# A change to a kernel

A Trainium2 kernel in raw Bass. Each change is traced through the code before it is run; then its result is given, and at the end why.

## The inputs

From the reference program:

~~~python
kernel_name = 'mk_xattn_ffn_d2_seqx_r4_1d6c0f'
~~~

The reference program's inputs, by name, type and shape:

~~~text
x: float32 [16, 128, 256]
ctx_1024: float32 [16, 128, 256]
fside_Bx16xSxS2_0: float32 [16, 16, 128, 128]
fside_SxS2_0: float32 [128, 128]
mask_BxS2_bf0: bool [16, 128]
mask_SxS2_bk0: bool [128, 128]
L0_xattn_Wq: float32 [256, 256]
L0_xattn_bq: float32 [256]
L0_xattn_Wk: float32 [256, 256]
L0_xattn_bk: float32 [256]
L0_xattn_Wv: float32 [256, 256]
L0_xattn_bv: float32 [256]
L0_xattn_Wo: float32 [256, 256]
L0_xattn_bo: float32 [256]
L0_ffn_gate_w: float32 [14, 256]
L0_ffn_w1: float32 [14, 256, 512]
L0_ffn_b1: float32 [14, 512]
L0_ffn_w2: float32 [14, 512, 256]
L0_ffn_b2: float32 [14, 256]
L1_xattn_Wq: float32 [256, 256]
L1_xattn_Wk: float32 [256, 256]
L1_xattn_Wv: float32 [256, 256]
L1_xattn_Wo: float32 [256, 256]
L1_ffn_Wfc_s: float32 [256, 1024]
L1_ffn_bfc_s: float32 [1024]
L1_ffn_Wproj_s: float32 [1024, 256]
L1_ffn_bproj_s: float32 [256]
L1_ffn_Wr: float32 [256, 8]
L1_ffn_Wfc: float32 [8, 256, 1024]
L1_ffn_bfc: float32 [8, 1024]
L1_ffn_Wproj: float32 [8, 1024, 256]
L1_ffn_bproj: float32 [8, 256]
~~~

## The kernel

This version passes the check below. Parts that the changes do not touch are left out, as marked.

~~~python
from contextlib import ExitStack
import concourse.bass as bass
from concourse import mybir
F32 = mybir.dt.float32
I32 = mybir.dt.int32
U32 = mybir.dt.uint32
U8 = mybir.dt.uint8
ALU = mybir.AluOpType
ACT = mybir.ActivationFunctionType
AX = mybir.AxisListType
P = 128
B = 16
D = 256
DC = D // P
H = 16
HD = D // H
HG = 4
NG = H // HG
VW = 2 * HD
# ... lines 20 to 27 left out
        self.layer, self.E, self.F, self.w1, self.w2, self.b2, self.act = layer, experts, hidden, w1, w2, b2, act
# ... lines 29 to 32 left out
def build(nc, a, out):
    with ExitStack() as top:
        top.enter_context(nc.allow_non_contiguous_dma(reason="small tables of the router"))
        names, phase_sems = [0], []
        def sem(name):
            names[0] += 1
            phase_sems.append(nc.alloc_semaphore(f"{name}_{names[0]}"))
            return phase_sems[-1]
# ... lines 41 to 44 left out
        def alloc(stack):
            def sb(name, shape, dt=F32):
                names[0] += 1
                return stack.enter_context(nc.sbuf_tensor(f"{name}_{names[0]}", shape, dt))
            return sb
        sb = alloc(top)
        c = {}
        c["X"] = sb("X", [P, B, D])
        c["Hn"] = sb("Hn", [P, B, D])
        c["ST"] = sb("ST", [P, B, 6])
# ... lines 55 to 58 left out
        for layer, experts_ in ((0, 14), (1, 8)):
            c[f"LG{layer}"] = sb(f"LG{layer}", [P, B, experts_])
        c["ident"] = sb("ident", [P, P])
        c["before"] = sb("before", [P, P])
        c["ones"] = sb("ones", [P, P])
        c["vecT0"] = sb("vecT0", [P, 60])
        c["vecT1"] = sb("vecT1", [P, 72])
        c["bqs"] = sb("bqs", [P, DC])
        c["bv"] = sb("bv", [P, D])
        c["bo"] = sb("bo", [P, D])
        c["gT0"] = sb("gT0", [P, DC, 14])
        c["gT1"] = sb("gT1", [P, DC, 8])
        c["hmask"] = sb("hmask", [P, 8])
# ... lines 72 to 77 stand in the diff
        with ExitStack() as keep:
            c["zeros"] = alloc(keep)("zeros", [P, D])
            c["slots_zeroed"] = nc.alloc_semaphore("slots_zeroed")
            c["WT"] = alloc(keep)("WT", [P, 8, DC, D])
            setup(nc, sem, alloc, a, c)
            end_phase()
            attention(nc, sem, alloc, a, c, 0)
            end_phase()
            c["base"] = alloc(keep)("base", [P, B, D])
            r = table(nc, alloc(keep), moe0)
            with ExitStack() as held:
# ... lines 89 to 95 stand in the diff
            attention(nc, sem, alloc, a, c, 1, r)
            end_phase()
        r = table(nc, alloc(top), moe1)
        w = expert_weights(nc, alloc(top), moe1)
        route(nc, sem, alloc, a, c, moe1, r, w)
        end_phase()
        shared_expert(nc, sem, alloc, c, moe1, r, 0)
        end_phase()
        experts(nc, sem, alloc, c, moe1, r, w)
        end_phase()
        shared_expert(nc, sem, alloc, c, moe1, r, 1, out)
        end_phase()
def setup(nc, sem, alloc, a, c):
    with ExitStack() as stack:
        sb = alloc(stack)
        wst = sb("wst", [P, 8, DC, D])
# ... lines 112 to 116 left out
        bank = [stack.enter_context(nc.psum_tensor(f"setup_bank{i}", [P, 512], F32)) for i in range(8)]
        loaded_x = [sem(f"loaded_x{q}") for q in range(4)]
        loaded_w, loaded_small = sem("loaded_w"), sem("loaded_small")
        var_ready, root_ready, ln_step = sem("var_ready"), sem("root_ready"), sem("ln_step")
        made, ident_ready, transposed, evacuated, step = (
            sem("made"), sem("ident_ready"), sem("transposed"), sem("evacuated"), sem("dve_step"))
        mats = [a[f"L{l}_xattn_{w}"] for l in range(2) for w in ("Wq", "Wk", "Wv", "Wo")]
# ... lines 124 to 134 stand in the diff
                (vec0[0:2], a["L0_xattn_bq"].rearrange("(c p) -> c p", p=P)),
                (vec0[2:4], a["L0_xattn_bk"].rearrange("(c p) -> c p", p=P)),
                (vec0[4:60], a["L0_ffn_b1"].rearrange("e (c p) -> (e c) p", p=P)),
                (vec1[0:64], a["L1_ffn_bfc"].rearrange("e (c p) -> (e c) p", p=P)),
                (vec1[64:72], a["L1_ffn_bfc_s"].rearrange("(c p) -> c p", p=P)),
                (gst[:], a["L0_ffn_gate_w"]),
                (c["gT1"][:], a["L1_ffn_Wr"].rearrange("(c p) e -> p c e", p=P)),
                (c["bv"][:], bcast(a["L0_xattn_bv"].rearrange("(o d) -> o d", o=1), [P, D])),
                (c["bo"][:], bcast(a["L0_xattn_bo"].rearrange("(o d) -> o d", o=1), [P, D])),
                (m1u[:], a["mask_SxS2_bk0"]),
# ... lines 145 to 150 stand in the diff
            pool.memset(c["ident"][:], 0.0)
            pool.memset(c["before"][:], 0.0)
# ... lines 153 to 160 left out
            pool.affine_select(out=c["hmask"][:], in_=c["hmask"][:], compare_op=ALU.is_ge, fill=0.0,
                               base=0, pattern=[[-HD, 8]], channel_multiplier=1).then_inc(made, 1)
            pool.wait_ge(made, 2)
            pool.affine_select(out=c["hmask"][:], in_=c["hmask"][:], compare_op=ALU.is_ge, fill=0.0,
                               base=HD - 1, pattern=[[HD, 8]], channel_multiplier=-1).then_inc(made, 1)
            ln_root(c, pool, var_ready, root_ready)
        @block.tensor
        def _(pe):
            pe.wait_ge(ident_ready, 1)
            pe.wait_ge(loaded_w, 16 * len(mats))
            for m in range(8):
                if m >= 5:
                    pe.wait_ge(evacuated, m - 4)
# ... lines 174 to 179 left out
            pe.transpose(bank[5][:, 0:60], vec0[:], c["ident"][0:60, 0:60]).then_inc(transposed, 1)
            pe.transpose(bank[6][:, 0:72], vec1[:], c["ident"][0:72, 0:72]).then_inc(transposed, 1)
            for ci in range(DC):
                last = pe.transpose(bank[7][:, ci * 14:(ci + 1) * 14], gst[:, ci * P:(ci + 1) * P],
                                    c["ident"][0:14, 0:14])
# ... lines 185 to 193 stand in the diff
            dve.wait_ge(transposed, 10)
            dve.tensor_copy(c["vecT1"][:], bank[6][:, 0:72])
            dve.wait_ge(transposed, 11)
            dve.tensor_copy(c["gT0"][:].rearrange("p c e -> p (c e)"), bank[7][:, 0:DC * 14])
            dve.wait_ge(loaded_small, 16 * 10)
            dve.tensor_copy(m1f[:], m1u[:]).then_inc(step, 1)
# ... lines 200 to 210 stand in the diff
        last = dve.bn_aggr(c["MV"][:, b], c["ST"][:, b])
    last.then_inc(step, 1)
    dve.wait_ge(step, B + 1)
    dve.tensor_scalar(c["nmr"][:], c["MV"][:, :, 1], EPS, None, ALU.add).then_inc(var_ready, 1)
    dve.wait_ge(root_ready, 1)
    dve.scalar_tensor_tensor(c["nmr"][:], c["MV"][:, :, 0], -1.0, c["rstd"][:], ALU.mult, ALU.mult).then_inc(step, 1)
    dve.wait_ge(step, B + 2)
def ln_root(c, pool, var_ready, root_ready):
    pool.wait_ge(var_ready, 1)
    pool.tensor_tensor(c["rstd"][:], c["nmr"][:], c["mhalf"][:], ALU.pow).then_inc(root_ready, 1)
def attention(nc, sem, alloc, a, c, layer, r=None):
    E = (14, 8)[layer]
# ... lines 223 to 231 stand in the diff
        vaug = [sb(f"vaug{i}", [P, H, VW]) for i in two]
        U = sb("U", [P, H, P])
        E_ = sb("E", [P, H, P])
        ET = sb("ET", [P, H, P])
        mx = [sb(f"mx{i}", [P, H]) for i in two]
        nmx = [sb(f"nmx{i}", [P, H]) for i in two]
# ... lines 238 to 248 left out
        hb = [sb(f"hb{i}", [P, D]) for i in two]
        hT = sb("hT", [P, DC, P])
# ... lines 251 to 256 stand in the diff
            amh = sb("amh", [P, P])
        else:
            y = [[sb(f"y{i}_{j}", [P, D]) for j in two] for i in range(4)]
# ... lines 260 to 262 left out
            rsa = [sb(f"rsa{i}", [P, 1]) for i in two]
            nma = [sb(f"nma{i}", [P, 1]) for i in two]
# ... lines 265 to 270 stand in the diff
        xn_ready = sem("xn_ready")
        bias_ready = sem("bias_ready")
        in_done = sem("in_done")
        xcT_ready = sem("xcT_ready")
        qk_done, v_done = sem("qk_done"), sem("v_done")
        qkT_ready = sem("qkT_ready")
        kblk_ready = sem("kblk_ready")
        v_ready = sem("v_ready")
# ... lines 279 to 284 left out
        o_done = sem("o_done")
# ... lines 286 to 291 left out
        xo_step = sem("xo_step")
# ... lines 293 to 313 left out
        block = stack.enter_context(nc.Block())
# ... lines 315 to 322 left out
        def next_k(b, par, k):
            return k + par
        @block.sync
        def _(sp):
            if layer == 0:
                pad = a["mask_BxS2_bf0"].rearrange("b s -> (b s)").rearrange("(o n) -> o n", o=1)
# ... lines 329 to 338 stand in the diff
                        heads = slice(8 * half, 8 * half + 8)
                        sp.dma_start(fs[par][:, heads], a["fside_Bx16xSxS2_0"][b].rearrange("h t s -> t h s")[:, heads]
                                     ).then_inc(fs_loaded[par], 16)
                    if isinstance(b, int) and b < 4:
                        slots = c["xg"].shape[0] // P
                        some = slice(b * slots // 4, (b + 1) * slots // 4)
                        sp.dma_start(c["xg"].rearrange("(p r) d -> p r d", p=P)[:, some],
                                     bcast(c["zeros"][:].rearrange("p (r d) -> p r d", r=1),
                                           [P, some.stop - some.start, D])).then_inc(c["slots_zeroed"], 16)
            tiles(sp, tile)
        @block.gpsimd
        def _(pool):
            if layer == 0:
                for i in two:
                    pool.memset(vaug[i][:], 1.0).then_inc(vones_ready, 1)
                pool.wait_ge(amb_ready, 1)
            def bias(b, par, k):
# ... lines 356 to 361 left out
            def tile(b, par, k):
                if layer == 0 and upto(b, B - 2):
                    bias(b + 1, 1 - par, next_k(b, par, k))
                if after(b, 2):
                    root(b - 2, par)
# ... lines 367 to 376 left out
            def add_moe(b):
# ... lines 378 to 382 left out
                pool.tensor_tensor(y1[:], y1[:], c["base"][:, b], ALU.add).then_inc(moe_step, 1)
                pool.wait_ge(moe_step, MOE_STEPS * (b - LEAD) + 3)
                pool.tensor_tensor(y1[:], y1[:], y2[:], ALU.add).then_inc(moe_step, 1)
# ... lines 386 to 388 left out
                pool.tensor_tensor(c["X"][:, b], c["X"][:, b], y1[:], ALU.add).then_inc(moe_step, 1)
# ... lines 390 to 392 left out
            if layer == 0:
                bias(0, 0, 0)
                tiles(pool, tile)
# ... lines 396 to 403 stand in the diff
                for b in range(4, 8):
                    fetch(b)
# ... lines 406 to 415 left out
            root(B - 1, 1)
        @block.tensor
# ... lines 418 to 433 stand in the diff
                if after(b, 1):
# ... lines 435 to 441 stand in the diff
                                             w[:, ci, co * P:(co + 1) * P], xcT[par][:, j * DC + ci],
                                             start=(ci == 0), stop=(ci == DC - 1))
                last.then_inc(qk_done, 1)
            def project_v(b, par):
                if after(b, 1):
                    pe.wait_ge(v_ready, b)
                if after(b, 3):
                    pe.wait_ge(xo_step, 2 * (b - 3) + 1)
                for ci in range(DC):
                    last = pe.matmul(V[:, 0:D], xcT[par][:, DC + ci], wv[:, ci], start=(ci == 0), stop=(ci == DC - 1))
                last.then_inc(v_done, 1)
            def scores(b, par, g):
                if g == 0:
                    pe.wait_ge(qkT_ready, b + 1)
                if g % 2 == 0:
                    pe.wait_ge(kblk_ready, DC * b + (g // 2 + 1))
                if after(b, 1) or g >= 2:
                    pe.wait_ge(mx_ready, NG * b + g - 1)
                ch, lo = g // 2, (g % 2) * HG
# ... lines 461 to 463 left out
            def turn_e(b, g):
                pe.wait_ge(e_ready, NG * b + g + 1)
                if after(b, 1) or g >= 2:
                    pe.wait_ge(eT_ready, NG * b + g - 1)
# ... lines 468 to 476 stand in the diff
                for j in range(HG):
                    last = pe.matmul(O[VW * j:VW * j + VW, g * P:(g + 1) * P], vaug[par][:, HG * g + j],
                                     ET[:, HG * g + j], start=True, stop=True)
                last.then_inc(o_done, 1)
            def turn_back(b):
                pe.wait_ge(oT_ready, b + 1)
                if upto(b, B - 3):
                    pe.wait_ge(xcT_ready, b + 3)
# ... lines 485 to 489 left out
            def turn_out(b):
                pe.wait_ge(on_ready, b + 1)
                if upto(b, B - 3):
                    pe.wait_ge(qkT_ready, b + 3)
                if after(b, 1):
                    pe.wait_ge(onT_ready, b)
                for i in range(DC):
                    last = pe.transpose(QK[:, i * P:(i + 1) * P], on[:, i * P:(i + 1) * P], c["ident"][:])
# ... lines 498 to 504 stand in the diff
                for ci in range(DC):
                    last = pe.matmul(V[:, 0:D], onT[:, ci], wo[:, ci], start=(ci == 0), stop=(ci == DC - 1))
# ... lines 507 to 514 stand in the diff
                    last = pe.transpose(V[:, D + i * P:D + (i + 1) * P], hb[par][:, i * P:(i + 1) * P],
                                        c["ident"][:])
# ... lines 517 to 522 left out
            def tile(b, par, k):
                nxt = upto(b, B - 2)
# ... lines 525 to 544 left out
                if after(b, 1):
                    outputs(b - 1, 1 - par, 3)
                if after(b, 2):
# ... lines 548 to 561 stand in the diff
            turn_out(B - 2)
            turn_e(B - 1, 3)
            outputs(B - 1, 1, 2)
            turn_h(B - 3, 1)
            outputs(B - 1, 1, 3)
# ... lines 567 to 575 left out
        @block.scalar
        def _(act):
            def qk_out(b, par):
# ... lines 579 to 593 stand in the diff
                if after(b, 1):
                    act.wait_ge(et_done, NG * (b - 1) + g + 1)
                for h in range(HG * g, HG * g + HG):
                    last = act.activation(E_[:, h], U[:, h], ACT.Exp, bias=nmx[par][:, h:h + 1], scale=twice)
                last.then_inc(e_ready, 1)
            def et_out(b, g):
                act.wait_ge(et_done, NG * b + g + 1)
                if after(b, 1):
                    act.wait_ge(o_done, NG * (b - 1) + g + 1)
                act.activation(ET[:, HG * g:HG * g + HG].rearrange("p h t -> p (h t)"), TE[g % 2][:],
                               ACT.Copy).then_inc(eT_ready, 1)
            def o_out(b):
                act.wait_ge(o_done, NG * b + NG)
                if after(b, 1):
                    act.wait_ge(ob_done, b)
                act.activation(oT[:].rearrange("p g t -> p (g t)"), O[:], ACT.Copy).then_inc(oT_ready, 1)
            def hT_out(b):
# ... lines 611 to 613 left out
                act.activation(hT[:].rearrange("p c t -> p (c t)"), V[:, D:2 * D], ACT.Copy).then_inc(hT_ready, 1)
            def keep_h(b, par):
                act.wait_ge(h_ready, b + 1)
                act.activation(c["Hn"][:, b], hb[par][:], ACT.Copy).then_inc(h_kept, 1)
# ... lines 618 to 648 left out
        def _(dve):
            def mask():
# ... lines 651 to 654 left out
                dve.tensor_tensor(amb[:], amb[:], bcast(amh[:].rearrange("p (o s) -> p o s", o=1), [P, B, P]),
                                  ALU.add).then_inc(amb_ready, 1)
            def normed(b, par):
                if after(b, 2):
                    dve.wait_ge(in_done, b - 1)
# ... lines 660 to 667 left out
                dve.tensor_scalar(xn[par][:], c["X"][:, b], scale_, shift, ALU.mult, ALU.add).then_inc(xn_ready, 1)
            def lead(b):
# ... lines 670 to 679 left out
                dve.tensor_tensor(x, x, y1[:], ALU.add).then_inc(lead_step, 1)
                dve.wait_ge(lead_step, 4 * b + 4)
            def stats_ahead(b, par):
# ... lines 683 to 685 left out
                dve.bn_stats(sta[:], c["X"][:, b]).then_inc(sta_ready, 1)
# ... lines 687 to 689 left out
                dve.wait_ge(sta_ready, 2 * b + 2)
                dve.tensor_scalar(vea[par][:], mva[par][:, 1:2], EPS, None, ALU.add).then_inc(vea_ready, 1)
# ... lines 692 to 702 stand in the diff
                                  bcast(kT[par][:, ch:ch + 1], [P, 8, P]),
                                  bcast(c["hmask"][:].rearrange("p (h o) -> p h o", o=1), [P, 8, P]), ALU.mult
                                  ).then_inc(kblk_ready, 1)
            def v_out(b, par):
# ... lines 707 to 719 stand in the diff
                    dve.wait_ge(bias_ready, b + 1)
                if after(b, 1):
                    dve.wait_ge(e_ready, NG * (b - 1) + g + 1)
# ... lines 723 to 729 left out
                dve.wait_ge(mx_step, NG * b + g + 1)
                dve.tensor_scalar(nmx[par][:, HG * g:HG * g + HG], mx[par][:, HG * g:HG * g + HG], -twice, None,
                                  ALU.mult).then_inc(mx_ready, 1)
            def divide(b):
# ... lines 734 to 737 left out
                dve.reciprocal(rz[:], ob[:, :, HD]).then_inc(rz_step, 1)
# ... lines 739 to 745 left out
            def turned(b):
# ... lines 747 to 749 left out
                dve.tensor_copy(onT[:].rearrange("p c t -> p (c t)"), QK[:, 0:D]).then_inc(onT_ready, 1)
            def projected(b):
                dve.wait_ge(wo_done, b + 1)
                if layer == 0:
                    dve.tensor_tensor(xo[:], V[:, 0:D], c["bo"][:], ALU.add).then_inc(xo_step, 1)
                else:
                    dve.tensor_copy(xo[:], V[:, 0:D]).then_inc(xo_step, 1)
            def residual(b, par):
                dve.wait_ge(xo_step, 2 * b + 1)
                dve.tensor_tensor(c["X"][:, b], c["X"][:, b], xo[:], ALU.add).then_inc(xo_step, 1)
                dve.wait_ge(xo_step, 2 * b + 2)
                dve.memset(gate[:], 0.0)
                dve.bn_stats(st[:], c["X"][:, b]).then_inc(x_ready, 1)
# ... lines 763 to 770 left out
                dve.tensor_scalar(ve[par][:], mv[par][:, 1:2], EPS, None, ALU.add).then_inc(ve_ready, 1)
# ... lines 772 to 779 left out
                dve.tensor_scalar(hb[par][:], c["X"][:, b], rs[par][:], nm[par][:], ALU.mult, ALU.add
                                  ).then_inc(h_ready, 1)
            def logits_out(b):
                dve.wait_ge(lg_done, b + 1)
                dve.tensor_copy(LG[:, b], V[:, 0:E]).then_inc(lg_ready, 1)
            def tile(b, par, k):
                nxt = upto(b, B - 2)
                if after(b, 2):
                    divide(b - 2)
# ... lines 789 to 795 stand in the diff
                    in_out(b + 1, 1 - par)
                maxima(b, par, 1)
                k_out(b, par, 1)
                if upto(b, B - 3):
                    normed(b + 2, par)
                if layer == 1 and upto(b, B - 4):
                    stats_ahead(b + 3, 1 - par)
                if after(b, 3):
# ... lines 804 to 810 stand in the diff
                if after(b, 2):
                    residual(b - 2, par)
            if layer == 1:
# ... lines 814 to 816 left out
            if layer == 0:
                mask()
            if layer == 1:
# ... lines 820 to 831 stand in the diff
            layer_norm(B - 3, 1)
# ... lines 833 to 845 left out
def after(b, n):
    return not isinstance(b, int) or b >= n
def upto(b, n):
    return not isinstance(b, int) or b <= n
def paired(eng, n, step, first=2):
    turns = (n - first - 2) // 2
    for i in range(first):
        step(i, i % 2, i // 2)
    with eng.Fori(0, turns) as i:
        step(i * 2 + first, 0, i + first // 2)
        step(i * 2 + first + 1, 1, i + first // 2)
    for i in range(first + 2 * turns, n):
        step(i, i % 2, i // 2)
def table(nc, keep, moe):
    E, S, layer = moe.E, moe.slots, moe.layer
# ... lines 861 to 871 left out
def expert_weights(nc, keep, moe):
    return {
        "w1": keep("w1", [P, moe.E * DC * moe.F]),
        "w2": keep("w2", [P, moe.E * moe.FC * D]),
        "loaded": nc.alloc_semaphore(f"weights_loaded{moe.layer}"),
    }
def route(nc, sem, alloc, a, c, moe, r, w):
    E, S, layer = moe.E, moe.slots, moe.layer
    with ExitStack() as stack:
        sb = alloc(stack)
        two = range(2)
# ... lines 883 to 904 left out
        bank = [stack.enter_context(nc.psum_tensor(f"route{layer}_bank{i}", [P, 512], F32)) for i in two]
# ... lines 906 to 910 left out
        block = stack.enter_context(nc.Block())
        @block.sync
        def _(sp):
            sp.dma_start(r["b2"][0:E], moe.b2).then_inc(kept_loaded, 16)
            if layer == 1:
                sp.dma_start(r["b2"][E:E + 1], a["L1_ffn_bproj_s"].rearrange("(o d) -> o d", o=1)
                             ).then_inc(kept_loaded, 16)
                sp.dma_start(r["w1_shared"][:], a["L1_ffn_Wfc_s"].rearrange("(c p) f -> p c f", p=P)
                             ).then_inc(kept_loaded, 16)
                sp.dma_start(r["w2_shared"][:], a["L1_ffn_Wproj_s"].rearrange("(c p) d -> p c d", p=P)
                             ).then_inc(kept_loaded, 16)
            for e in range(E):
                sp.dma_start(w["w1"][:, e * DC * moe.F:(e + 1) * DC * moe.F].rearrange("p (c f) -> p c f", c=DC),
                             moe.w1[e].rearrange("(c p) f -> p c f", p=P)).then_inc(w["loaded"], 16)
                sp.dma_start(w["w2"][:, e * moe.FC * D:(e + 1) * moe.FC * D].rearrange("p (c d) -> p c d", d=D),
                             moe.w2[e].rearrange("(c p) d -> p c d", p=P)).then_inc(w["loaded"], 16)
            sp.wait_ge(kept_loaded, 16 * (1 + 3 * layer))
        @block.scalar
        def _(act):
            act.wait_ge(diff_ready, 1)
            act.activation(e2[:], diff[:], ACT.Exp).then_inc(e2_ready, 1)
        @block.tensor
        def _(pe):
            pe.wait_ge(both_ready, 1)
            m = both[:].rearrange("p b e -> p (b e)")
            pe.matmul(bank[0][:, 0:B * E], c["before"][:], m, start=True, stop=True)
            pe.matmul(bank[1][:, 0:B * E], c["ones"][:], m, start=True, stop=True).then_inc(ranks_done, 1)
        @block.gpsimd
        def _(pool):
            pool.iota(iota_e[:], [[1, E]], base=0, channel_multiplier=0, allow_small_or_imprecise_dtypes=True)
            pool.iota(iota_b[:], [[P, B]], base=0, channel_multiplier=0, allow_small_or_imprecise_dtypes=True)
            pool.iota(iota_s[:], [[1, S]], base=0, channel_multiplier=0, allow_small_or_imprecise_dtypes=True
                      ).then_inc(iotas_ready, 1)
        @block.vector
        def _(dve):
# ... lines 946 to 977 left out
            src, to = pre, cnt
            link(dve.tensor_copy(src[:, 1:B + 1].rearrange("p b e -> p (b e)"), bank[1][:, 0:B * E]))
            for d in (1, 2, 4, 8):
                dve.tensor_copy(to[:, 1:d + 1], src[:, 1:d + 1])
                link(dve.tensor_tensor(to[:, d + 1:], src[:, d + 1:], src[:, 1:B + 1 - d], ALU.add))
                src, to = to, src
# ... lines 984 to 1004 left out
def shared_expert(nc, sem, alloc, c, moe, r, half, out=None):
    FC, E = moe.FC, moe.E
# ... lines 1007 to 1009 left out
    with ExitStack() as stack:
        sb = alloc(stack)
        two = range(2)
# ... lines 1013 to 1017 left out
        bank = [stack.enter_context(nc.psum_tensor(f"shared{half}_bank{i}", [P, 512], F32)) for i in range(8)]
        T, HB, Y = bank[0:2], bank[2:6], bank[6:8]
        ones_ready = sem("ones_ready")
# ... lines 1021 to 1033 left out
        block = stack.enter_context(nc.Block())
        @block.sync
        def _(sp):
            if half == 1:
                def store(b, par, k):
                    sp.wait_ge(routed_added, b + 1)
                    sp.dma_start(out[b], c["X"][:, b]).then_inc(stored, 16)
                paired(sp, B, store)
                sp.wait_ge(stored, 16 * B)
        @block.gpsimd
        def _(pool):
# ... lines 1045 to 1071 left out
        def _(pe):
# ... lines 1073 to 1098 left out
            def tile(n, par, k):
                if upto(n, HALF - 2):
                    up(n + 1, 1 - par)
                if upto(n, HALF - 3):
                    turn(n + 2, par)
                down(n, par)
# ... lines 1105 to 1110 left out
        def _(act):
            def tile(n, par, k):
                if after(n, 2):
                    act.wait_ge(y_done, n - 1)
                for f in range(FC):
                    act.wait_ge(hid_done, FC * n + f + 1)
                    act.activation(hid[par][:, f], HB[f % 4][:, 0:P], moe.act, bias=c["vecT1"][:, 64 + f:65 + f]
                                   ).then_inc(hid_ready, 1)
            paired(act, HALF, tile)
        @block.vector
        def _(dve):
# ... lines 1122 to 1132 left out
                dve.scalar_tensor_tensor(c["X"][:, b], y[buf][0][:], w[0], c["X"][:, b], ALU.mult, ALU.add
                                         ).then_inc(routed_step, 1)
                dve.wait_ge(routed_step, b + 1)
                dve.scalar_tensor_tensor(c["X"][:, b], y[buf][1][:], w[1], c["X"][:, b], ALU.mult, ALU.add
                                         ).then_inc(routed_added, 1)
            def tile(n, par, k):
                if half == 1:
                    add_routed(n * 2, 2 * par, k)
                if upto(n, HALF - 3):
                    in_out(n + 2, par)
                dve.wait_ge(y_done, n + 1)
                dve.tensor_tensor(c["X"][:, n + lo], c["X"][:, n + lo], Y[par][:, 0:D], ALU.add).then_inc(y_added, 1)
                dve.wait_ge(y_added, n + 1)
                if half == 1:
                    add_routed(n * 2 + 1, 2 * par + 1, k)
# ... lines 1148 to 1150 left out
def experts(nc, sem, alloc, c, moe, r, w):
# ... lines 1152 to 1154 left out
    with ExitStack() as stack:
        sb = alloc(stack)
        two = range(2)
# ... lines 1158 to 1162 left out
        bank = [stack.enter_context(nc.psum_tensor(f"experts{moe.layer}_bank{i}", [P, 512], F32)) for i in range(8)]
# ... lines 1164 to 1173 left out
        block = stack.enter_context(nc.Block())
        @block.sync
        def _(sp):
            def get(n, par, k):
                if after(n, 2):
                    sp.wait_ge(xT_done, n - 1)
                sp.dma_start(rows[par][:], row_block(c["xg"], n)).then_inc(rows_loaded[par], 16)
            paired(sp, n_slots, get)
        @block.gpsimd
        def _(pool):
            def store(n, par, k):
                pool.wait_ge(y_ready, n + 1)
                pool.dma_start(row_block(c["yg"], n), yb[par][:]).then_inc(y_stored[par], 16)
            paired(pool, n_slots, store)
            for i in two:
                pool.wait_ge(y_stored[i], 16 * ((n_slots + 1 - i) // 2))
        @block.tensor
        def _(pe):
# ... lines 1192 to 1234 left out
        def _(act):
            def slot(n, par, k):
                e = act.value_load(r["expert"][0:1, at(n)], min_val=0, max_val=E - 1)
                if after(n, 2):
                    act.wait_ge(y_done, n - 1)
                for f in range(FC):
                    if moe.layer == 0:
                        bias = c["vecT0"][:, bass.ds(e * FC + (4 + f), 1)]
                    else:
                        bias = c["vecT1"][:, bass.ds(e * FC + f, 1)]
                    act.wait_ge(hid_done, FC * n + f + 1)
                    act.activation(hid[par][:, f], HB[f % 4][:, 0:P], moe.act, bias=bias).then_inc(hid_ready, 1)
            paired(act, n_slots, slot)
        @block.vector
        def _(dve):
# ... lines 1250 to 1254 left out
            def bring_w1(n, par):
                e = dve.value_load(r["expert"][0:1, at(n)], min_val=0, max_val=E - 1)
                for q in range(NP):
                    if after(n, 2) or NP * n + q >= 2:
                        dve.wait_ge(hid_done, n * FC + CF * (q - 1))
                    of = w["w1"][:, bass.ds(e * (DC * moe.F), DC * moe.F)].rearrange("p (c f) -> p c f", c=DC)
# ... lines 1261 to 1273 left out
            bring_w1(0, 0)
            bring_w1(1, 1)
# ... lines 1276 to 1297 stand in the diff
            for b in range(B):
                send_rows(pool, c, r, b, rows_sent)
# ... lines 1300 to 1335 stand in the diff
    import concourse.bacc as _bacc
    from concourse import mybir as _mybir
# ... lines 1338 to 1348 left out
~~~

## The check

Each version is built for the chip and then run in the instruction-level simulator with its race detector on. The run must end, and the outputs must be finite and agree with the reference within bounds. A version can fail by a data race, a semaphore race, a deadlock, NaN or inf, wrong values, a read of memory that it has not written, or a refusal by the build. The simulator fills memory that was never written with NaN and refuses most reads of bytes that still belong to an earlier tile.

## Change 1, to the kernel above

~~~diff
--- before.py
+++ after.py
@@ -72,6 +72,8 @@
         c["M1"] = sb("M1", [P, P])
         c["rowany"] = sb("rowany", [P, 1])
         c["xg"] = nc.dram_tensor("slot_rows", (max_slots(14) * P, D), F32, kind="Internal").ap()
+        c["k1"] = nc.dram_tensor("layer1_k", (B, P, D), F32, kind="Internal").ap()
+        c["v1"] = nc.dram_tensor("layer1_v", (B, P, H * VW), F32, kind="Internal").ap()
         c["yg"] = nc.dram_tensor("slot_outputs", (max_slots(14) * P, D), F32, kind="Internal").ap()
         moe0 = Moe(0, 14, 512, a["L0_ffn_w1"], a["L0_ffn_w2"], a["L0_ffn_b2"], ACT.Gelu)
         moe1 = Moe(1, 8, 1024, a["L1_ffn_Wfc"], a["L1_ffn_Wproj"], a["L1_ffn_bproj"], ACT.Gelu_apprx_tanh)
@@ -89,7 +91,7 @@
                 w = expert_weights(nc, alloc(held), moe0)
                 route(nc, sem, alloc, a, c, moe0, r, w)
                 end_phase()
-                dispatch(nc, sem, alloc, c, moe0, r)
+                dispatch(nc, sem, alloc, a, c, moe0, r)
                 end_phase()
                 experts(nc, sem, alloc, c, moe0, r, w)
                 end_phase()
@@ -124,11 +126,11 @@
         block = stack.enter_context(nc.Block())
         @block.sync
         def _(sp):
-            for m, w in enumerate(mats):
-                sp.dma_start(wst[:, m], w.rearrange("(c p) i -> p c i", p=P)).then_inc(loaded_w, 16)
             for q in range(4):
                 some = slice(q * B // 4, (q + 1) * B // 4)
                 sp.dma_start(c["X"][:, some], a["x"].rearrange("b t d -> t b d")[:, some]).then_inc(loaded_x[q], 16)
+            for m, w in enumerate(mats):
+                sp.dma_start(wst[:, m], w.rearrange("(c p) i -> p c i", p=P)).then_inc(loaded_w, 16)
         @block.scalar
         def _(act):
             small = [
@@ -145,6 +147,10 @@
             ]
             for to, of in small:
                 act.dma_start(to, of).then_inc(loaded_small, 16)
+            for m in range(8):
+                act.wait_ge(transposed, m + 1)
+                act.activation(c["WT"][:, m].rearrange("p c o -> p (c o)"), bank[m % 5][:], ACT.Copy
+                               ).then_inc(evacuated, 1)
         @block.gpsimd
         def _(pool):
             pool.memset(c["zeros"][:], 0.0)
@@ -185,9 +191,11 @@
             last.then_inc(transposed, 1)
         @block.vector
         def _(dve):
-            for m in range(8):
-                dve.wait_ge(transposed, m + 1)
-                dve.tensor_copy(c["WT"][:, m].rearrange("p c o -> p (c o)"), bank[m % 5][:]).then_inc(evacuated, 1)
+            for b in range(B):
+                if b % (B // 4) == 0:
+                    dve.wait_ge(loaded_x[b // (B // 4)], 16)
+                dve.bn_stats(c["ST"][:, b], c["X"][:, b]).then_inc(ln_step, 1)
+            ln_scales(c, dve, var_ready, root_ready, ln_step)
             dve.wait_ge(transposed, 9)
             dve.tensor_copy(c["vecT0"][:], bank[5][:, 0:60])
             dve.tensor_scalar(c["bqs"][:], bank[5][:, 0:DC], 0.5 * HD ** -0.5, None, ALU.mult)
@@ -200,11 +208,6 @@
             dve.wait_ge(step, 1)
             dve.tensor_scalar(c["M1"][:], m1f[:], 1.0e9, -1.0e9, ALU.mult, ALU.add)
             dve.tensor_reduce(c["rowany"][:], m1f[:], AX.X, ALU.max)
-            for b in range(B):
-                if b % (B // 4) == 0:
-                    dve.wait_ge(loaded_x[b // (B // 4)], 16)
-                dve.bn_stats(c["ST"][:, b], c["X"][:, b]).then_inc(ln_step, 1)
-            ln_scales(c, dve, var_ready, root_ready, ln_step)
 def ln_scales(c, dve, var_ready, root_ready, step):
     dve.wait_ge(step, B)
     for b in range(B):
@@ -223,9 +226,9 @@
     with ExitStack() as stack:
         sb = alloc(stack)
         two = range(2)
-        ctx_sb = [sb(f"ctx{i}", [P, D]) for i in two]
+        IC = (2 * DC, DC)[layer]
         xn = [sb(f"xn{i}", [P, D]) for i in two]
-        xcT = [sb(f"xcT{i}", [P, 2 * DC, P]) for i in two]
+        xcT = [sb(f"xcT{i}", [P, IC, P]) for i in two]
         qT = [sb(f"qT{i}", [P, DC, P]) for i in two]
         kT = [sb(f"kT{i}", [P, DC, P]) for i in two]
         kblk = [sb(f"kblk{i}", [P, DC, 8, P]) for i in two]
@@ -251,6 +254,7 @@
         bank = [stack.enter_context(nc.psum_tensor(f"attn{layer}_bank{i}", [P, 512], F32)) for i in range(8)]
         IN, QK, V, S, TE, O = bank[0], bank[1], bank[2], bank[3:5], bank[5:7], bank[7]
         if layer == 0:
+            ctx_sb = [sb(f"ctx{i}", [P, D]) for i in two]
             fs = [sb(f"fs{i}", [P, H, P]) for i in two]
             amb = sb("amb", [P, B, P])
             padu = sb("padu", [P, B, P], U8)
@@ -265,6 +269,7 @@
         wq, wk, wv, wo = (c["WT"][:, 4 * layer + i] for i in range(4))
         scale, twice = (0.5 * HD ** -0.5, 2.0) if layer == 0 else (HD ** -0.5, 1.0)
         ctx_loaded = [sem(f"ctx_loaded{i}") for i in two]
+        kv_loaded = [sem(f"kv_loaded{i}") for i in two]
         fs_loaded = [sem(f"fs_loaded{i}") for i in two]
         small_loaded, amh_ready = sem("small_loaded"), sem("amh_ready")
         amb_ready, vones_ready = sem("amb_ready"), sem("vones_ready")
@@ -329,10 +334,18 @@
                 sp.dma_start(padu[:].rearrange("p b s -> p (b s)"), bcast(pad, [P, B * P])).then_inc(small_loaded, 16)
                 sp.dma_start(amh[:], a["fside_SxS2_0"]).then_inc(small_loaded, 16)
             def tile(b, par, k):
-                if after(b, 2):
-                    sp.wait_ge(in_done, b - 1)
-                sp.dma_start(ctx_sb[par][:], a["ctx_1024"][b]).then_inc(ctx_loaded[par], 16)
-                if layer == 0:
+                if layer == 1:
+                    if after(b, 2):
+                        sp.wait_ge(kblk_ready, DC * (b - 1))
+                    sp.dma_start(kT[par][:].rearrange("p c s -> p (c s)"), c["k1"][b]).then_inc(kv_loaded[par], 16)
+                    if after(b, 2):
+                        sp.wait_ge(o_done, NG * (b - 1))
+                    sp.dma_start(vaug[par][:].rearrange("p h w -> p (h w)"), c["v1"][b]
+                                 ).then_inc(kv_loaded[par], 16)
+                else:
+                    if after(b, 2):
+                        sp.wait_ge(in_done, b - 1)
+                    sp.dma_start(ctx_sb[par][:], a["ctx_1024"][b]).then_inc(ctx_loaded[par], 16)
                     if after(b, 2):
                         sp.wait_ge(mx_ready, NG * (b - 1))
                     for half in two:
@@ -396,8 +409,6 @@
             else:
                 for b in range(4):
                     fetch(b)
-                for i in two:
-                    pool.memset(vaug[i][:], 1.0).then_inc(vones_ready, 1)
                 for b in range(LEAD):
                     root_ahead(b)
                 add_moe(LEAD)
@@ -418,16 +429,18 @@
         def _(pe):
             def bring(b, par, k):
                 pe.wait_ge(xn_ready, b + 1)
-                pe.wait_ge(ctx_loaded[par], 16 * k + 16)
+                if layer == 0:
+                    pe.wait_ge(ctx_loaded[par], 16 * k + 16)
                 if after(b, 3):
                     pe.wait_ge(on_ready, b - 2)
                 if after(b, 1):
                     pe.wait_ge(xcT_ready, b)
                 for i in range(DC):
-                    pe.transpose(IN[:, i * P:(i + 1) * P], xn[par][:, i * P:(i + 1) * P], c["ident"][:])
-                for i in range(DC):
-                    last = pe.transpose(IN[:, (DC + i) * P:(DC + i + 1) * P], ctx_sb[par][:, i * P:(i + 1) * P],
-                                        c["ident"][:])
+                    last = pe.transpose(IN[:, i * P:(i + 1) * P], xn[par][:, i * P:(i + 1) * P], c["ident"][:])
+                if layer == 0:
+                    for i in range(DC):
+                        last = pe.transpose(IN[:, (DC + i) * P:(DC + i + 1) * P],
+                                            ctx_sb[par][:, i * P:(i + 1) * P], c["ident"][:])
                 last.then_inc(in_done, 1)
             def project_qk(b, par):
                 pe.wait_ge(xcT_ready, b + 1)
@@ -435,7 +448,7 @@
                     pe.wait_ge(qkT_ready, b)
                 if after(b, 3):
                     pe.wait_ge(onT_ready, b - 2)
-                for j, w in enumerate((wq, wk)):
+                for j, w in enumerate((wq, wk)[:2 - layer]):
                     for co in range(DC):
                         for ci in range(DC):
                             last = pe.matmul(QK[:, (j * DC + co) * P:(j * DC + co + 1) * P],
@@ -468,9 +481,12 @@
                 for j in range(HG):
                     last = pe.transpose(TE[g % 2][:, j * P:(j + 1) * P], E_[:, HG * g + j], c["ident"][:])
                 last.then_inc(et_done, 1)
-            def outputs(b, par, g):
+            def outputs(b, par, g, k=None):
                 if g == 0:
-                    pe.wait_ge(v_ready, b + 1)
+                    if layer == 0:
+                        pe.wait_ge(v_ready, b + 1)
+                    else:
+                        pe.wait_ge(kv_loaded[par], 32 * k + 32)
                     if after(b, 1):
                         pe.wait_ge(oT_ready, b)
                 pe.wait_ge(eT_ready, NG * b + g + 1)
@@ -498,7 +514,7 @@
                 last.then_inc(onT_done, 1)
             def project_out(b):
                 pe.wait_ge(onT_ready, b + 1)
-                if upto(b, B - 3):
+                if upto(b, B - 3) and layer == 0:
                     pe.wait_ge(v_ready, b + 3)
                 if after(b, 1):
                     pe.wait_ge(lg_ready, b)
@@ -507,8 +523,10 @@
                 last.then_inc(wo_done, 1)
             def turn_h(b, par):
                 pe.wait_ge(h_ready, b + 1)
-                if upto(b, B - 4):
+                if upto(b, B - 4) and layer == 0:
                     pe.wait_ge(v_ready, b + 4)
+                elif upto(b, B - 4):
+                    pe.wait_ge(xo_step, 2 * (b + 1) + 1)
                 else:
                     pe.wait_ge(xo_step, 2 * b + 1)
                 for i in range(DC):
@@ -548,14 +566,15 @@
                     project_out(b - 2)
                 scores(b, par, 3)
                 turn_e(b, 1)
-                outputs(b, par, 0)
+                outputs(b, par, 0, k)
                 if after(b, 1):
                     turn_back(b - 1)
-                if nxt:
+                if nxt and layer == 0:
                     project_v(b + 1, 1 - par)
             bring(0, 0, 0)
             project_qk(0, 0)
-            project_v(0, 0)
+            if layer == 0:
+                project_v(0, 0)
             tiles(pe, tile)
             turn_e(B - 1, 2)
             outputs(B - 1, 1, 1)
@@ -579,15 +598,16 @@
                 act.wait_ge(qk_done, b + 1)
                 if after(b, 2):
                     act.wait_ge(s_done, NG * (b - 1))
+                if after(b, 2) and layer == 0:
                     act.wait_ge(kblk_ready, DC * (b - 1))
+                if layer == 1:
+                    act.activation(qT[par][:].rearrange("p c t -> p (c t)"), QK[:, 0:D], ACT.Copy, scale=scale
+                                   ).then_inc(qkT_ready, 1)
+                    return
                 for ch in range(DC):
                     q, k = (QK[:, (i * DC + ch) * P:(i * DC + ch + 1) * P] for i in two)
-                    if layer == 0:
-                        act.activation(qT[par][:, ch], q, ACT.Identity, bias=c["bqs"][:, ch:ch + 1], scale=scale)
-                        last = act.activation(kT[par][:, ch], k, ACT.Identity, bias=c["vecT0"][:, 2 + ch:3 + ch])
-                    else:
-                        act.activation(qT[par][:, ch], q, ACT.Copy, scale=scale)
-                        last = act.activation(kT[par][:, ch], k, ACT.Copy)
+                    act.activation(qT[par][:, ch], q, ACT.Identity, bias=c["bqs"][:, ch:ch + 1], scale=scale)
+                    last = act.activation(kT[par][:, ch], k, ACT.Identity, bias=c["vecT0"][:, 2 + ch:3 + ch])
                 last.then_inc(qkT_ready, 1)
             def exps(b, par, g):
                 act.wait_ge(mx_ready, NG * b + g + 1)
@@ -692,11 +712,14 @@
             def in_out(b, par):
                 dve.wait_ge(in_done, b + 1)
                 if after(b, 2):
-                    dve.wait_ge(v_done, b - 1)
-                dve.tensor_copy(xcT[par][:].rearrange("p c t -> p (c t)"), IN[:]).then_inc(xcT_ready, 1)
-            def k_out(b, par, ch):
+                    dve.wait_ge(v_done if layer == 0 else qk_done, b - 1)
+                dve.tensor_copy(xcT[par][:].rearrange("p c t -> p (c t)"), IN[:, 0:IC * P]).then_inc(xcT_ready, 1)
+            def k_out(b, par, ch, k=None):
                 if ch == 0:
-                    dve.wait_ge(qkT_ready, b + 1)
+                    if layer == 0:
+                        dve.wait_ge(qkT_ready, b + 1)
+                    else:
+                        dve.wait_ge(kv_loaded[par], 32 * k + 32)
                     if after(b, 2):
                         dve.wait_ge(s_done, NG * (b - 1))
                 dve.tensor_tensor(kblk[par][:, ch],
@@ -707,13 +730,8 @@
                 dve.wait_ge(v_done, b + 1)
                 if after(b, 2):
                     dve.wait_ge(o_done, NG * (b - 1))
-                to = vaug[par][:, :, 0:HD]
-                of = V[:, 0:D].rearrange("p (h d) -> p h d", d=HD)
-                if layer == 0:
-                    dve.tensor_tensor(to, of, c["bv"][:].rearrange("p (h d) -> p h d", d=HD), ALU.add
-                                      ).then_inc(v_ready, 1)
-                else:
-                    dve.tensor_copy(to, of).then_inc(v_ready, 1)
+                dve.tensor_tensor(vaug[par][:, :, 0:HD], V[:, 0:D].rearrange("p (h d) -> p h d", d=HD),
+                                  c["bv"][:].rearrange("p (h d) -> p h d", d=HD), ALU.add).then_inc(v_ready, 1)
             def maxima(b, par, g):
                 dve.wait_ge(s_done, NG * b + g + 1)
                 if layer == 0 and g == 0:
@@ -789,7 +807,8 @@
                 maxima(b, par, 0)
                 if after(b, 2):
                     turned(b - 2)
-                v_out(b, par)
+                if layer == 0:
+                    v_out(b, par)
                 if after(b, 3):
                     layer_norm(b - 3, 1 - par)
                 if nxt:
@@ -804,7 +823,7 @@
                     logits_out(b - 3)
                 maxima(b, par, 2)
                 if nxt:
-                    k_out(b + 1, 1 - par, 0)
+                    k_out(b + 1, 1 - par, 0, next_k(b, par, k))
                 if after(b, 2):
                     projected(b - 2)
                 maxima(b, par, 3)
@@ -820,12 +839,13 @@
                 lead(1)
                 stats_ahead(1, 1)
             in_out(0, 0)
-            k_out(0, 0, 0)
+            k_out(0, 0, 0, 0)
             normed(1, 1)
             if layer == 1:
                 lead(2)
                 stats_ahead(2, 0)
-            dve.wait_ge(vones_ready, 2)
+            if layer == 0:
+                dve.wait_ge(vones_ready, 2)
             tiles(dve, tile)
             divide(B - 2)
             turned(B - 2)
@@ -1276,22 +1296,50 @@
             paired(dve, n_slots, slot)
 def row_block(rows, n):
     return rows.rearrange("(s p) d -> s p d", p=P)[n]
-def dispatch(nc, sem, alloc, c, moe, r):
+def dispatch(nc, sem, alloc, a, c, moe, r):
     E = moe.E
+    wk, wv = c["WT"][:, 5], c["WT"][:, 6]
     with ExitStack() as stack:
         sb = alloc(stack)
         two = range(2)
         gst = [sb(f"gst{i}", [P, E]) for i in two]
         gT = [sb(f"gTs{i}", [E, P]) for i in two]
-        bank = [stack.enter_context(nc.psum_tensor(f"dispatch_bank{i}", [P, 512], F32)) for i in range(4)]
-        GT, B2 = bank[0:2], bank[2:4]
+        ctx = [sb(f"ctx{i}", [P, D]) for i in two]
+        cT = [sb(f"cT{i}", [P, DC, P]) for i in two]
+        kT = [sb(f"kT{i}", [P, DC, P]) for i in two]
+        va = [sb(f"va{i}", [P, H, VW]) for i in two]
+        bank = [stack.enter_context(nc.psum_tensor(f"dispatch_bank{i}", [P, 512], F32)) for i in range(8)]
+        GT, B2, CT, KV = bank[0:2], bank[2:4], bank[4:6], bank[6:8]
         rows_sent = sem("rows_sent")
+        ctx_loaded = [sem(f"ctx_loaded{i}") for i in two]
+        ones_ready = sem("ones_ready")
         g_ready = sem("g_ready")
         gT_done = sem("gT_done")
         gT_ready = sem("gT_ready")
         b2_done = sem("b2_done")
         base_ready = sem("base_ready")
+        cT_done = sem("cT_done")
+        cT_ready = sem("cT_ready")
+        kv_done = sem("kv_done")
+        kv_ready = sem("kv_ready")
+        kv_stored = [sem(f"kv_stored{i}") for i in two]
         block = stack.enter_context(nc.Block())
+        @block.sync
+        def _(sp):
+            def store(b, par):
+                sp.wait_ge(kv_ready, 2 * b + 2)
+                sp.dma_start(c["k1"][b], kT[par][:].rearrange("p c s -> p (c s)")).then_inc(kv_stored[par], 16)
+                sp.dma_start(c["v1"][b], va[par][:].rearrange("p h w -> p (h w)")).then_inc(kv_stored[par], 16)
+            def tile(b, par, k):
+                if after(b, 2):
+                    sp.wait_ge(cT_done, b - 1)
+                sp.dma_start(ctx[par][:], a["ctx_1024"][b]).then_inc(ctx_loaded[par], 16)
+                if after(b, 1):
+                    store(b - 1, 1 - par)
+            paired(sp, B, tile)
+            store(B - 1, 1)
+            for i in two:
+                sp.wait_ge(kv_stored[i], 32 * (B // 2))
         @block.gpsimd
         def _(pool):
             pool.wait_ge(c["slots_zeroed"], 16 * 4)
@@ -1300,36 +1348,82 @@
             pool.wait_ge(rows_sent, 16 * TOPK * B)
         @block.tensor
         def _(pe):
-            def tile(b, par, k):
+            def turn_ctx(b, par, k):
+                pe.wait_ge(ctx_loaded[par], 16 * k + 16)
+                if after(b, 2):
+                    pe.wait_ge(cT_ready, b - 1)
+                for i in range(DC):
+                    last = pe.transpose(CT[par][:, i * P:(i + 1) * P], ctx[par][:, i * P:(i + 1) * P], c["ident"][:])
+                last.then_inc(cT_done, 1)
+            def turn_gates(b, par):
                 pe.wait_ge(g_ready, b + 1)
                 if after(b, 2):
                     pe.wait_ge(gT_ready, b - 1)
                 pe.transpose(GT[par][0:E, 0:P], gst[par][:], c["ident"][:]).then_inc(gT_done, 1)
+            def tile(b, par, k):
+                if upto(b, B - 2):
+                    turn_ctx(b + 1, 1 - par, k + par)
+                    turn_gates(b + 1, 1 - par)
+                pe.wait_ge(cT_ready, b + 1)
+                if after(b, 2):
+                    pe.wait_ge(kv_ready, 2 * (b - 1))
+                for co in range(DC):
+                    for ci in range(DC):
+                        pe.matmul(KV[par][:, co * P:(co + 1) * P], wk[:, ci, co * P:(co + 1) * P], cT[par][:, ci],
+                                  start=(ci == 0), stop=(ci == DC - 1))
+                for ci in range(DC):
+                    last = pe.matmul(KV[par][:, D:2 * D], cT[par][:, ci], wv[:, ci], start=(ci == 0), stop=(ci == DC - 1))
+                last.then_inc(kv_done, 1)
                 pe.wait_ge(gT_ready, b + 1)
                 if after(b, 2):
                     pe.wait_ge(base_ready, b - 1)
                 pe.matmul(B2[par][:, 0:D], gT[par][:], r["b2"][:], start=True, stop=True).then_inc(b2_done, 1)
+            turn_ctx(0, 0, 0)
+            turn_gates(0, 0)
             paired(pe, B, tile)
         @block.scalar
         def _(act):
-            def tile(b, par, k):
+            act.wait_ge(ones_ready, 2)
+            def gates_out(b, par):
                 act.wait_ge(gT_done, b + 1)
                 if after(b, 2):
                     act.wait_ge(b2_done, b - 1)
                 act.activation(gT[par][:], GT[par][0:E, 0:P], ACT.Copy).then_inc(gT_ready, 1)
+            def tile(b, par, k):
+                if upto(b, B - 2):
+                    gates_out(b + 1, 1 - par)
+                act.wait_ge(kv_done, b + 1)
+                if after(b, 2):
+                    act.wait_ge(kv_stored[par], 32 * k)
+                act.activation(kT[par][:].rearrange("p c s -> p (c s)"), KV[par][:, 0:D], ACT.Copy
+                               ).then_inc(kv_ready, 1)
+                act.activation(va[par][:, :, 0:HD], KV[par][:, D:2 * D].rearrange("p (h d) -> p h d", d=HD), ACT.Copy
+                               ).then_inc(kv_ready, 1)
+            gates_out(0, 0)
             paired(act, B, tile)
         @block.vector
         def _(dve):
+            for i in two:
+                dve.memset(va[i][:], 1.0).then_inc(ones_ready, 1)
             def gates(b, par):
                 if after(b, 2):
                     dve.wait_ge(gT_done, b - 1)
                 dve.tensor_copy(gst[par][:], r["G"][:, b]).then_inc(g_ready, 1)
+            def ctx_out(b, par):
+                dve.wait_ge(cT_done, b + 1)
+                if after(b, 2):
+                    dve.wait_ge(kv_done, b - 1)
+                dve.tensor_copy(cT[par][:].rearrange("p c t -> p (c t)"), CT[par][:, 0:D]).then_inc(cT_ready, 1)
             def tile(b, par, k):
                 if upto(b, B - 2):
-                    gates(b + 1, 1 - par)
+                    ctx_out(b + 1, 1 - par)
+                if upto(b, B - 3):
+                    gates(b + 2, par)
                 dve.wait_ge(b2_done, b + 1)
                 dve.tensor_tensor(c["base"][:, b], B2[par][:, 0:D], c["Hn"][:, b], ALU.add).then_inc(base_ready, 1)
             gates(0, 0)
+            gates(1, 1)
+            ctx_out(0, 0)
             paired(dve, B, tile)
 def kernel(**inputs):
     import numpy as _np
~~~

### Trace

1. Hunks in order.
 - build: DRAM `k1` (B,P,D) and `v1` (B,P,H*VW); `dispatch` gains `a`.
 - setup: x is loaded before the weights; WT evacuation moves from Vector to Scalar; bn_stats and `ln_scales` move to the front of Vector.
 - attention buffers: `IC` is 4 or 2; `ctx_sb` exists only in layer 0; `kv_loaded` is new. SP loads kT and vaug in layer 1, and the layer-1 vaug memset goes.
 - PE: `bring`, `project_qk`, `outputs`, `project_out`, `turn_h` and `project_v` become layer dependent.
 - Scalar: `qk_out` does q only in layer 1. Vector: `in_out`, `k_out`, `v_out` and the `vones_ready` wait change.
 - dispatch: context transpose, K/V matmuls, Scalar evacuation, stores; 8 banks.

2. Setup. Does the move close a cycle? PE at m=5 needs `evacuated` 1, which Scalar gives after `transposed` 1, using bank 0. At m=7 it needs 3. Scalar's DMA issues come first and wait for nothing. Vector waits for `loaded_x` 16 each, then `root_ready` from Pool. Pool reaches `ln_root` after its own `made` steps. Neither chain needs Vector's later `transposed` 9 work. PSUM to SBUF fp32 is legal for Scalar. No cycle on the printed lines.

3. dispatch, K/V path. For b=0, `turn_ctx(0,0,0)` needs `ctx_loaded[0]` 16, and Vector `ctx_out(0,0)` gives `cT_ready` 1. PE tile 0 turns context 1 with k+par = 0, so it needs `ctx_loaded[1]` 16. Tile 1 turns context 2 with k = 0+1, needing `ctx_loaded[0]` 32, and `cT_ready` 1. KV[0] receives K in columns 0:256 and V in 256:512, exactly one 2 KiB bank. For b=2, PE waits `kv_ready` 2, both Scalar reads of b=0, before it reuses KV[0]. Scalar waits `kv_stored[0]` 32 at k=1, both stores of b=0. The last `kv_stored` wait is 32*8 = 256 per parity. The memset to 1.0 of `va` precedes Scalar's writes through `ones_ready` 2, so the ones column travels with `v1`. Does PE stall on `g_ready`? `gates(0)` and `gates(1)` run before `ctx_out(0)`, and tile b makes gates b+2 once `gT_done` b+1 stands. PE issues that transpose in `turn_gates(b)`, before tile b's B2 matmul. It closes.

4. Layer-1 loads. Can `kv_loaded` be met by the wrong DMA? The loads of b=0 bring `kv_loaded[0]` to 32. The kT load of b=2 waits `kblk_ready` 2, which `k_out(0)` gives only after it has seen 32. So the 32 is always both loads of b=0, even when PE waits later. The vaug load of b=2 waits `o_done` 4. `k_out(b + 1, 1 - par, 0, next_k(b, par, k))` at b=1 passes k=1: wait 64 on parity 0, right. For b=15, `outputs` waits 32*7+32 = 256, which is the last value.

5. `bring`, `project_qk`, `in_out`, `qk_out` in layer 1. IN columns 0:256 are written and `IN[:, 0:IC * P]` is 0:256. xcT is reused after `qk_done` b-1; its only layer-1 reader is the Q projection of b-2, and that projection is what brings `qk_done` to b-1. QK columns 0:256 hold q alone. `wq, wk` sliced by `[:1]` leaves only wq. qT reuse is held by `s_done`. These close.

6. V bank waits. Which wait replaces `v_ready` in `turn_h`? The new line for layer 1 and b up to 12 is `pe.wait_ge(xo_step, 2 * (b + 1) + 1)`. At b=0 this is `xo_step` 3.
 Incrementers of `xo_step`: `projected(b)` adds 1, and `residual(b, par)` adds 1 in its X add. `residual` waits 2b+1 and then 2b+2, so the count is 1 after `projected(0)`, 2 after `residual(0)`, and 3 only after `projected(1)`.

7. What does `projected(1)` need? `dve.wait_ge(wo_done, b + 1)` with b=1 is `wo_done` 2, given by `project_out(1)` on PE. That function has `if after(b, 1): pe.wait_ge(lg_ready, b)`, so it waits for `lg_ready` 1. The only increment of that is `logits_out(0)`, which waits `lg_done` 1.

8. What gives `lg_done` 1? The gate matmul lines are left out, but their operand is the transposed h of tile 0: `hT_out` copies `V[:, D:2 * D]`, which `turn_h(0)` writes, and then raises `hT_ready`. So `logits_out(0)` comes after `turn_h(0)`. Is there a placement of `turn_h(0)` that helps? If it stands before `project_out(1)` in PE's stream, PE stops at it and never reaches `project_out(1)`. If it stands after, `project_out(1)` stops first on `lg_ready` 1, whose logits need `turn_h(0)`. Either way the cycle is `turn_h(0)` → `xo_step` 3 → `projected(1)` → `wo_done` 2 → `project_out(1)` → `lg_ready` 1 → `logits_out(0)` → `turn_h(0)`.

9. Could the counts carry over and satisfy 3 early? `xo_step = sem("xo_step")` is allocated within each `attention` call, and the printed waits of the same function, `xo_step` 2*b+1 at b=0, presume a zero start. Middle trip b=6: the wait is 15, while `residual(6)` leaves 14, so the same gap of one exists. The last tiles take the `else`, 2*b+1, which `h_ready` b+1 already implies; the loop never arrives there.
 In layer 0 the branch is still `v_ready` b+4, supplied by `v_out(b + 3)`, which does not depend on `project_out(b + 1)`. Layer 0 is therefore free of this cycle.

10. Remaining: `project_out` in layer 1 loses `v_ready`, but `project_v` is gone too, so no V-projection write needs guarding. `v_out` and `vones_ready` are guarded by the layer on Vector. The new operands use PSUM from Scalar and Vector only, which agrees with the Trainium skill's PSUM page on who may reach it.

11. Weighing. The dispatch and load paths close on printed counts. The wait in layer 1's `turn_h(0)` asks for an increment one projection too far ahead, and that projection waits for logits made from the same `turn_h`. This holds on every schedule and needs no timing chance. Layer 1 attention is expected to stop with PE waiting, before any output is stored. The forecast is a deadlock.

Verdict before the run: it deadlocks (chance of passing: 3 in 100).

### Result

The version deadlocked.

~~~text
DeadlockException: Deadlock detected!
simulate(): machine quiescent with 19 timeline(s) still parked — deadlock:
  core 0 I-11642: parked on SemWait { wait: SyncWait { sync_type: semaphore, id: 127, ant_name: Some("o_done_311"), wait_mode: sem_ge_reg, wait_value: None, wait_reg: Some("SP_tmp_4873") }, receive_overhead_ns: 0 }
  core 0 I-5071: parked on SemWait { wait: SyncWait { sync_type: semaphore, id: 138, ant_name: Some("ve_ready_322"), wait_mode: sem_ge_imm, wait_value: Some(2), wait_reg: None }, receive_overhead_ns: 35 }
  core 0 I-5464: parked on SemWait { wait: SyncWait { sync_type: semaphore, id: 135, ant_name: Some("xo_step_319"), wait_mode: sem_ge_imm, wait_value: Some(3), wait_reg: None }, receive_overhead_ns: 29 }
[cut]
~~~

## Trying a fix

Steps 6 to 8 found this fault: "xo_step_319" with wait_value 3, on the line of I-5464, is the wait in `turn_h(0)`, 2 * (0 + 1) + 1. The waits on "o_done_311" and "ve_ready_322" likely follow from that stop. The message is cut. Layer 1 needs only `2 * b + 1`.

~~~diff
--- before.py
+++ after.py
@@ -526,6 +526,4 @@
                 if upto(b, B - 4) and layer == 0:
                     pe.wait_ge(v_ready, b + 4)
-                elif upto(b, B - 4):
-                    pe.wait_ge(xo_step, 2 * (b + 1) + 1)
                 else:
                     pe.wait_ge(xo_step, 2 * b + 1)
~~~

Layer 1 now takes the `else` wait, count 1 for tile 0, which `projected(0)` gives before `h_ready`, so the cycle opens. Bank V stays guarded: layer 1 has no V projection, and `project_out(b)` waits `lg_ready` b, after the previous logits and hT reads. No space is added. The risk is a second fault in layer 1 behind the first, in left-out lines or the new loads; the printed counts of `kv_loaded`, `kblk_ready` and `o_done` close. Chance of passing: 87 in 100.

The patched version passed the check.

The pass confirms that the deleted wait alone stopped layer 1 and that no second fault lay behind it in this check; the patched version was not run on a chip. The patch cures the fault and gives up no other line of the change. The kept `else` wait adds no order: `h_ready` b+1 implies it, as step 9 says. The forecast's "hT reads" rest partly on left-out gate lines.

## Why change 1 failed

A wait whose increment depends on the waiting engine's later work is never met; the rule follows from the code's own order. Before the change `turn_h` waited for `v_ready` b+4, given by `v_out(b + 3)`, which does not wait for `project_out(b + 1)`.

The Trainium skill's page on debugging hangs names unsatisfiable semaphore waits as a cause of hangs, so a chip would hang too (not run).

The trace in hindsight. Steps 6 to 8 decided it, and the run of the patched version bears them out. Step 5 is false where it says "QK columns 0:256 hold q alone": `turn_out` also transposes into `QK[:, i * P:(i + 1) * P]`, ordered against the q projection by its `qkT_ready` wait and by the `onT_ready` wait of `project_qk`. Step 10 is false in "use PSUM from Scalar and Vector only": PE writes the new CT and KV banks. Step 8 rested on left-out gate matmul lines and left PE's order open; the message names no engine, but the other printed layer-1 wait for `xo_step` 3, in `residual(1)`, stands behind the `projected(1)` that gives the count, so the park is that of PE at `turn_h(0)` with `project_out(1)` still to come. The pass shows that the dispatch and load paths of steps 3 and 4 hold in the simulator.

To carry over. When a removed stage's wait is replaced by a count on another semaphore, list which call makes that increment, and check that it does not depend on work the waiting engine issues later.
